# A change to a kernel

A Trainium2 kernel in raw Bass. Each change is traced through the code before it is run; then its result is given, and at the end why.

## The inputs

The reference program's inputs, by name, type and shape:

~~~text
x: float32 [8, 512, 512]
ctx_768: float32 [8, 512, 384]
mask_BxS2_bf1: bool [8, 512]
L0_attn_Wq: float32 [512, 1024]
L0_attn_bq: float32 [1024]
L0_attn_Wk: float32 [512, 1024]
L0_attn_bk: float32 [1024]
L0_attn_Wv: float32 [512, 1024]
L0_attn_bv: float32 [1024]
L0_attn_Wo: float32 [1024, 512]
L0_attn_bo: float32 [512]
L0_xattn_Wq: float32 [512, 512]
L0_xattn_Wk: float32 [384, 512]
L0_xattn_Wv: float32 [384, 512]
L0_xattn_Wo: float32 [512, 512]
L0_ffn_w_gate: float32 [1536, 512]
L0_ffn_w_up: float32 [1536, 512]
L0_ffn_w_down: float32 [512, 1536]
~~~

## The kernel

This version passes the check below. Parts that the changes do not touch are left out, as marked.

~~~python
from contextlib import ExitStack
import concourse.bass as bass
from concourse import mybir
F32 = mybir.dt.float32
F32R = mybir.dt.float32r
I16 = mybir.dt.int16
U16 = mybir.dt.uint16
U8 = mybir.dt.uint8
ALU = mybir.AluOpType
ACT = mybir.ActivationFunctionType
AX_X = mybir.AxisListType.X
AX_XY = mybir.AxisListType.XY
RMAX = bass.bass_isa.ReduceOp.max
P = 128
B, S, D, CD = 8, 512, 512, 384
T = B * S
DK = D // P
CK = CD // P
NT = S // P
NH = 16
HB = B // 2
HD = 64
HP = NH // 2
XD = D // NH
XG = D // P
FF = 1536
# ... lines 27 to 29 left out
EPS = 1e-5
# ... lines 31 to 38 left out
    def sb(self, name, shape, dt=F32):
        return self.ctx.enter_context(self.nc.sbuf_tensor(f"{self.tag}_{name}", shape, dt))
    def ps(self, name, shape, dt=F32):
        return self.ctx.enter_context(self.nc.psum_tensor(f"{self.tag}_{name}", shape, dt))
    def sem(self, name):
        self.sems.append(self.nc.alloc_semaphore(f"{self.tag}_{name}"))
        return self.sems[-1]
# ... lines 46 to 48 left out
def f32(ap):
    return ap.bitcast(F32)
def self_attention_stage(nc, env):
    ident, mhalf = env["ident"], env["minus_half"]
    o_raw, wsp, xd, x1d = env["o_raw"], env["w_split"], env["x"], env["x1"]
    weights = [env[n].rearrange("(k p) (m n) -> m p k n", p=P, n=P) for n in ("Wk", "Wq", "Wv")]
# ... lines 55 to 60 stand in the diff
    TR, AV = 5, 6
    EMPTY = (2, 6)
    PLAN = {True: {KM: (3, 3, 3, 3), QM: (0, 0, 0, 0, 6, 6), VM: (0, 0, 0, 0, 0, 0, 6, 6)},
            False: {KM: (5, 5, 2), QM: (0, 0, 3, 5, 4), VM: (0, 0, 0, 0, 0, 6, 6)}}
    with ExitStack() as ctx:
        sp = Space(nc, ctx, "sa")
        w_raw = sp.sb("w_raw", [P, 3, DK, P])
        wo_raw = sp.sb("wo_raw", [P, D])
        w = sp.sb("w", [P, 2, 3, 2, DK, P], F32R)
        wo_hi = sp.sb("wo_hi", [P, HP, D], F32R)
        wo_lo = sp.sb("wo_lo", [P, HP, D], F32R)
        b_raw = sp.sb("b_raw", [P, 2, HP])
        bias = sp.sb("bias", [P, 2, HP])
        bv = sp.sb("bv", [HD, NH])
        bo = sp.sb("bo", [P, D])
        xr = sp.sb("xr", [P, 2, D])
        xh = sp.sb("xh", [P, 2, DK, S], F32R)
        xl = sp.sb("xl", [P, 2, DK, S], F32R)
# ... lines 79 to 87 left out
        va = sp.sb("va", [P, 2, NT, 2, 2, HD], F32R)
# ... lines 89 to 94 left out
        osb = sp.sb("osb", [HD, 2, S])
        on = sp.sb("on", [P, 2, S])
        o = sp.sb("o", [P, HP, P])
        oh = sp.sb("oh", [P, HP, P], F32R)
        ol = sp.sb("ol", [P, HP, P], F32R)
        xb = sp.sb("xb", [P, 2, D])
        x1 = sp.sb("x1", [P, 2, D])
        xm = sp.sb("xm", [P, D])
        stats2 = sp.sb("stats2", [P, 6])
        mv2 = sp.sb("mv2", [P, 2])
        ve2 = sp.sb("ve2", [P, 1])
# ... lines 106 to 111 stand in the diff
        ov = sp.ps("ov", [P, S])
        ms = sp.ps("ms", [P, S])
        b_in = sp.sem("b_in")
        b_set = sp.sem("b_set")
        zeroed = sp.sem("zeroed")
# ... lines 117 to 133 left out
        pe_v = sp.sem("pe_v")
# ... lines 135 to 140 left out
        act_vt = sp.sem("act_vt")
        act_va = sp.sem("act_va")
        dve_vb = sp.sem("dve_vb")
        pe_st = sp.sem("pe_st")
        dve_mx = sp.sem("dve_mx")
        act_ex = sp.sem("act_ex")
# ... lines 147 to 150 left out
        dve_el = sp.sem("dve_el")
        pe_av = sp.sem("pe_av")
        act_ov = sp.sem("act_ov")
        dve_on = sp.sem("dve_on")
        on_out = [sp.sem(f"on_out{i}") for i in range(2)]
# ... lines 156 to 160 left out
        pe_op = sp.sem("pe_op")
        dve_x1 = sp.sem("dve_x1")
        x1_out = [sp.sem(f"x1_out{i}") for i in range(2)]
        dve_st2 = sp.sem("dve_st2")
        pool_rs2 = sp.sem("pool_rs2")
        dve_xm = sp.sem("dve_xm")
        pe_xo = sp.sem("pe_xo")
# ... lines 168 to 173 stand in the diff
            b, i = s // HP + 1, s % HP - 2 - late
            return NT * b + i if 0 <= i < NT and 0 < b < B else None
        def out_tile(s, late):
            b, i = s // HP - 1, s % HP - 2 - late
            return NT * b + i if 0 <= i < NT and 0 <= b < B - 1 else None
# ... lines 179 to 185 left out
        def _(e):
            def load_raw(n):
                if n:
                    e.wait_ge(dve_w, 3 * n)
                for m in range(3):
                    e.dma_start(w_raw[:, m], weights[m][n]).then_inc(w_in, 16)
            def load_out_weights(k):
                if k:
                    e.wait_ge(dve_wo, k)
                e.dma_start(wo_raw[:, :], env["Wo"][k * P:(k + 1) * P, :]).then_inc(wo_in, 16)
# ... lines 196 to 199 left out
            def load_split(n):
                e.wait_ge(pe_v, n - 1)
                e.wait_ge(w_out, 16 * min(HP, n - 1))
                e.dma_start(f32(w[:, n % 2]), wsp[n % HP]).then_inc(w_back[n % 2], 16)
            def load_x(j):
                if j >= 2:
                    e.wait_ge(dve_xn, j - 1)
                e.dma_start(xr[:, j % 2], xd[rows(j)]).then_inc(xr_in[j % 2], 16)
            def store_heads(n):
                b, p = n // HP, n % HP
                e.wait_ge(dve_on, 2 * n + 2)
                e.dma_start(o_raw[p, :, b * S:(b + 1) * S], on[:, n % 2]).then_inc(on_out[n % 2], 16)
            def load_heads(j):
                for i in range(2):
                    e.wait_ge(on_out[i], 16 * (HP // 2) * (j // NT + 1))
                if j:
                    e.wait_ge(pool_ol, j)
                e.dma_start(o[:, :, :], o_raw[:, :, rows(j)].rearrange("k p t -> p k t")).then_inc(o_in, 16)
            def load_residual(j):
# ... lines 219 to 224 stand in the diff
            def store_residual(j):
                e.wait_ge(dve_x1, j + 1)
                e.dma_start(x1d[rows(j)], x1[:, j % 2]).then_inc(x1_out[j % 2], 16)
            def store_transposed(j):
                e.wait_ge(act_xo, j + 1)
                e.dma_start(env["xn2_hi"][:, :, rows(j)], f32(xo[:, j % 2])).then_inc(xo_out[j % 2], 16)
                e.wait_ge(dve_xo, j + 1)
                e.dma_start(env["xn2_lo"][:, :, rows(j)], f32(xol[:, j % 2])).then_inc(xo_out[j % 2], 16)
# ... lines 233 to 237 left out
            e.dma_start(bv[:, :], env["bv"].rearrange("(h d) -> d h", d=HD), allow_slow_non_contiguous=True).then_inc(b_in, 16)
            e.dma_start(bo[:, :], env["bo"].rearrange("(a n) -> a n", a=1).partition_broadcast(P)).then_inc(b_in, 16)
# ... lines 240 to 242 left out
            for G, s, t in slots():
                if t == 0 and HP <= s + 2 < N:
                    load_split(s + 2)
                if t == 0 and 0 <= s < HP:
                    load_out_weights(s)
                if t == 0 and out_tile(s, 2) is not None:
                    store_transposed(out_tile(s, 2))
                if t == 1 and out_tile(s, -1) is not None:
                    load_heads(out_tile(s, -1))
                if t == 2 and out_tile(s, -1) is not None:
                    load_residual(out_tile(s, -1))
                if t == 3 and norm_tile(s, -1) is not None:
                    load_x(norm_tile(s, -1))
                if t == keys_at(s) and s + 1 < N:
                    double_key(s + 1, 0)
# ... lines 258 to 265 stand in the diff
                if t == 7 and 0 <= s and s + 2 < HP:
                    store_split(s + 2)
# ... lines 268 to 286 stand in the diff
            def split_weights(n, m):
                e.wait_ge(w_in, 48 * n + 48)
                if n >= 2:
                    e.wait_ge(pe_v, n - 1)
                nc.scalar.activation(w[:, n % 2, m, 0], w_raw[:, m], ACT.Copy,
                                     scale=SCALE if m == QM else 1.0).then_inc(act_w, 1)
            def split_out_weights(k):
                e.wait_ge(wo_in, 16 * k + 16)
                nc.scalar.activation(wo_hi[:, k], wo_raw[:, :], ACT.Copy).then_inc(act_wo, 1)
            def transposed_x(j):
                b, i = j // NT, j % NT
                e.wait_ge(pe_xt, j + 1)
                nc.scalar.activation(xh[:, b % 2, :, rows(i)], ms[:, :].rearrange("p (k t) -> p k t", t=P),
                                     ACT.Copy).then_inc(act_xh, 1)
            def high_key(n, h):
                e.wait_ge(pe_k, n + 1)
                nc.scalar.activation(ks[own[h], n % 2, h], pj[own[h], 0], ACT.Identity,
                                     bias=bias[own[h], 0, n % HP:n % HP + 1]).then_inc(act_k, 1)
            def high_query(n, h):
                e.wait_ge(pe_q, n + 1)
                nc.scalar.activation(qs[own[h], n % 2, h], pj[own[h], 1], ACT.Identity,
                                     bias=bias[own[h], 1, n % HP:n % HP + 1]).then_inc(act_q, 1)
            def value(n):
                e.wait_ge(pe_v, n + 1)
                if n:
                    e.wait_ge(pe_vt, n)
                nc.scalar.activation(vt[:, :], pj[:, 0], ACT.Copy).then_inc(act_vt, 1)
            def high_value(n):
# ... lines 315 to 317 left out
                nc.scalar.activation(va[:, n % 2, :, :, 0], pj[:, 1].rearrange("p (k h d) -> p k h d", h=2, d=HD),
                                     ACT.Copy).then_inc(act_va, 1)
            def exponent(u):
# ... lines 321 to 323 left out
                nc.scalar.activation(ex[:, u % U], st[:, u % 2], ACT.Exp, bias=nm[:, u % U:u % U + 1],
                                     accum_out=sums[:, u % U:u % U + 1]).then_inc(act_ex, 1)
            def high_exponent(v):
# ... lines 327 to 329 left out
                nc.scalar.activation(eh[:, v % 2], tr[:, v % 2], ACT.Copy).then_inc(act_eh, 1)
            def second_half(n, h):
                e.wait_ge(pe_av, U * n + NT * h + NT)
                if n:
                    e.wait_ge(dve_on, 2 * n + h - 1)
                nc.scalar.activation(osb[:, h], ov[HD:P, :], ACT.Copy).then_inc(act_ov, 1)
            def high_heads(j):
                e.wait_ge(o_in, 16 * j + 16)
                if j:
                    e.wait_ge(pe_op, j)
                nc.scalar.activation(oh[:, :, :], o[:, :, :], ACT.Copy).then_inc(act_oh, 1)
            def transposed_out(j):
                e.wait_ge(pe_xo, j + 1)
                if j >= 2:
# ... lines 344 to 349 stand in the diff
            e.wait_ge(b_set, 2)
            for m in range(3):
                split_weights(0, m)
            for i in range(NT):
# ... lines 354 to 356 left out
            for G, s, t in slots():
# ... lines 358 to 373 left out
                if t in (1, 3, 5) and 0 <= s and s + 2 < HP:
# ... lines 375 to 378 left out
                if t == 4 and out_tile(s, -1) is not None:
                    high_heads(out_tile(s, -1))
                if t == queries_at(s) and s + 1 < N:
                    high_query(s + 1, 0)
                if t == queries_at(s) + 1 and s + 1 < N:
# ... lines 384 to 394 stand in the diff
                e.wait_ge(act_w, 3 * n + m + 1)
                if m == QM:
                    nc.vector.scalar_tensor_tensor(w[:, n % 2, m, 1], w_raw[:, m], SCALE, f32(w[:, n % 2, m, 0]),
                                                   ALU.mult, ALU.subtract).then_inc(dve_w, 1)
                else:
                    nc.vector.tensor_tensor(w[:, n % 2, m, 1], w_raw[:, m], f32(w[:, n % 2, m, 0]),
                                            ALU.subtract).then_inc(dve_w, 1)
            def split_out_weights(k):
                e.wait_ge(act_wo, k + 1)
                nc.vector.tensor_tensor(wo_lo[:, k], wo_raw[:, :], f32(wo_hi[:, k]), ALU.subtract).then_inc(dve_wo, 1)
            def statistics(j):
                e.wait_ge(xr_in[j % 2], 16 * (j // 2) + 16)
                nc.vector.bn_stats(stats[:, :], xr[:, j % 2]).then_inc(dve_st, 1)
            def aggregate(j):
                e.wait_ge(dve_st, 3 * j + 1)
                nc.vector.bn_aggr(mv[:, j % 2], stats[:, :]).then_inc(dve_st, 1)
                e.wait_ge(dve_st, 3 * j + 2)
                nc.vector.tensor_scalar(ve[:, :], mv[:, j % 2, 1:2], EPS, None, ALU.add).then_inc(dve_st, 1)
            def normalised(j):
# ... lines 414 to 416 left out
                nc.vector.tensor_scalar(xn[:, :], xr[:, j % 2], mv[:, j % 2, 0:1], rstd[:, 0:1],
                                        ALU.subtract, ALU.mult).then_inc(dve_xn, 1)
            def low_x(j):
                b, i = j // NT, j % NT
                e.wait_ge(act_xh, j + 1)
                nc.vector.tensor_tensor(xl[:, b % 2, :, rows(i)], ms[:, :].rearrange("p (k t) -> p k t", t=P),
                                        f32(xh[:, b % 2, :, rows(i)]), ALU.subtract).then_inc(dve_xl, 1)
            def low_key(n, h):
                e.wait_ge(act_k, 2 * n + h + 1)
                nc.vector.scalar_tensor_tensor(kl[own[h], n % 2, h], pj[own[h], 0],
                                               bias[own[h], 0, n % HP:n % HP + 1], f32(ks[own[h], n % 2, h]),
                                               ALU.add, ALU.subtract).then_inc(dve_k, 1)
            def low_query(n, h):
                e.wait_ge(act_q, 2 * n + h + 1)
                nc.vector.scalar_tensor_tensor(qs[other[h], n % 2, h], pj[own[h], 1],
                                               bias[own[h], 1, n % HP:n % HP + 1], f32(qs[own[h], n % 2, h]),
                                               ALU.add, ALU.subtract).then_inc(dve_q, 1)
            def low_value(n):
                e.wait_ge(act_va, n + 1)
                nc.vector.tensor_tensor(va[:, n % 2, :, :, 1], pj[:, 1].rearrange("p (k h d) -> p k h d", h=2, d=HD),
                                        f32(va[:, n % 2, :, :, 0]), ALU.subtract).then_inc(dve_vb, 1)
            def maximum(u):
                e.wait_ge(pe_st, u + 1)
                nc.vector.tensor_reduce(nm[:, u % U:u % U + 1], st[:, u % 2], AX_X, ALU.max,
                                        negate=True).then_inc(dve_mx, 1)
            def reciprocal(u):
                e.wait_ge(act_ex, u + 1)
                nc.vector.reciprocal(rs[:, u % U:u % U + 1], sums[:, u % U:u % U + 1]).then_inc(dve_rs, 1)
            def low_exponent(v):
                e.wait_ge(act_eh, v + 1)
                nc.vector.tensor_tensor(el[:, v % 2], tr[:, v % 2], f32(eh[:, v % 2]), ALU.subtract).then_inc(dve_el, 1)
# ... lines 448 to 456 stand in the diff
                e.wait_ge(pool_xb, j + 1)
                if j >= 2:
                    e.wait_ge(x1_out[j % 2], 16 * (j // 2))
                nc.vector.tensor_tensor(x1[:, j % 2], acc, xb[:, j % 2], ALU.add).then_inc(dve_x1, 1)
            def out_statistics(j):
                e.wait_ge(dve_x1, j + 1)
                nc.vector.bn_stats(stats2[:, :], x1[:, j % 2]).then_inc(dve_st2, 1)
            def out_aggregate(j):
                e.wait_ge(dve_st2, 3 * j + 1)
                nc.vector.bn_aggr(mv2[:, :], stats2[:, :]).then_inc(dve_st2, 1)
                e.wait_ge(dve_st2, 3 * j + 2)
                nc.vector.tensor_scalar(ve2[:, :], mv2[:, 1:2], EPS, None, ALU.add).then_inc(dve_st2, 1)
            def out_normalised(j):
                e.wait_ge(pool_rs2, j + 1)
                if j:
                    e.wait_ge(pe_xo, j)
                nc.vector.tensor_scalar(xm[:, :], x1[:, j % 2], mv2[:, 0:1], rstd2[:, 0:1],
                                        ALU.subtract, ALU.mult).then_inc(dve_xm, 1)
            def low_out(j):
# ... lines 476 to 481 stand in the diff
                aggregate(i)
                if i == 0:
                    for m in range(3):
                        split_weights(0, m)
# ... lines 486 to 493 left out
            for G, s, t in slots():
# ... lines 495 to 502 left out
                if t == 4 and out_tile(s, 0) is not None:
                    residual(out_tile(s, 0), ms[:, :])
                if t == 5 and out_tile(s, 1) is not None:
                    low_out(out_tile(s, 1))
# ... lines 507 to 521 left out
                if t in (1, 3, 5) and 0 <= s and s + 2 < HP:
# ... lines 523 to 525 left out
                if t == 3 and out_tile(s, 1) is not None:
                    out_normalised(out_tile(s, 1))
                if t == 3 and norm_tile(s, 0) is not None:
                    normalised(norm_tile(s, 0))
                if t == 4 and out_tile(s, 0) is not None:
                    out_statistics(out_tile(s, 0))
                if t == 6 and out_tile(s, 0) is not None:
# ... lines 533 to 547 stand in the diff
                e.wait_ge(dve_st, 3 * j + 3)
                nc.gpsimd.tensor_tensor(rstd[:, :], ve[:, :], mhalf[:, 0:1], ALU.pow).then_inc(pool_rs, 1)
            def out_deviation(j):
                e.wait_ge(dve_st2, 3 * j + 3)
                nc.gpsimd.tensor_tensor(rstd2[:, :], ve2[:, :], mhalf[:, 0:1], ALU.pow).then_inc(pool_rs2, 1)
            def divide(u):
                e.wait_ge(dve_rs, u + 1)
                nc.gpsimd.tensor_scalar(ex[:, u % U], ex[:, u % U], rs[:, u % U:u % U + 1], 1.0,
                                        ALU.mult, ALU.mult).then_inc(pool_n, 1)
            def low_heads(j):
                e.wait_ge(act_oh, j + 1)
                nc.gpsimd.tensor_tensor(ol[:, :, :], o[:, :, :], f32(oh[:, :, :]), ALU.subtract).then_inc(pool_ol, 1)
# ... lines 560 to 565 stand in the diff
            for G, s, t in slots():
                if 0 <= G - 1 < U * N:
                    divide(G - 1)
                if t == 0 and out_tile(s, 0) is not None:
                    residual_bias(out_tile(s, 0))
                if t == 1 and norm_tile(s, 0) is not None:
                    deviation(norm_tile(s, 0))
                if t == 5 and out_tile(s, -1) is not None:
# ... lines 574 to 584 stand in the diff
            def bank_free():
                if issued["x"]:
                    e.wait_ge(dve_xl, issued["x"])
                if issued["out"]:
                    e.wait_ge(dve_xo, issued["out"])
                if issued["product"]:
                    e.wait_ge(dve_x1, issued["product"])
            def transpose_x(j):
                bank_free()
                e.wait_ge(dve_xn, j + 1)
                for k in range(DK):
                    last = nc.tensor.transpose(ms[:, rows(k)], xn[:, rows(k)], ident[:, :])
                last.then_inc(pe_xt, 1)
                issued["x"] += 1
            def transpose_out(j):
                bank_free()
                e.wait_ge(dve_xm, j + 1)
                for k in range(DK):
                    last = nc.tensor.transpose(ms[:, rows(k)], xm[:, rows(k)], ident[:, :])
                last.then_inc(pe_xo, 1)
                issued["out"] += 1
            def projection(n, m, bank):
                b = n // HP
                passes = [(part, xx) for part, xx in ((0, xh), (1, xh), (0, xl))]
                for i, (part, xx) in enumerate(passes):
                    for k in range(DK):
                        yield nc.tensor.matmul(pj[:, bank], w[:, n % 2, m, part, k], xx[:, b % 2, k],
                                               start=(i == 0 and k == 0), stop=(i == 2 and k == DK - 1))
            def start_projection(n, m):
                if m == KM:
                    if n < HP:
                        e.wait_ge(act_w, 3 * n + 3)
                        e.wait_ge(dve_w, 3 * n + 3)
                    else:
                        e.wait_ge(w_back[n % 2], 16 * ((n - HP) // 2) + 16)
                    if n % HP == 0:
                        e.wait_ge(act_xh, NT * (n // HP) + NT)
                        e.wait_ge(dve_xl, NT * (n // HP) + NT)
                    if n:
                        e.wait_ge(act_vt, n)
                elif m == QM:
                    if n:
                        e.wait_ge(act_va, n)
                        e.wait_ge(dve_vb, n)
# ... lines 629 to 632 left out
            def value_tiles(n):
                e.wait_ge(act_vt, n + 1)
                e.wait_ge(act_q, 2 * n + 2)
                e.wait_ge(dve_q, 2 * n + 2)
                for kt in range(NT):
                    last = nc.tensor.transpose(pj[:, 1, rows(kt)], vt[:, rows(kt)], ident[:, :])
                last.then_inc(pe_vt, 1)
            def scores(u):
# ... lines 641 to 647 left out
                if u >= 2:
                    e.wait_ge(act_ex, u - 1)
                nc.tensor.matmul(st[:, u % 2], qs[:, n % 2, h, rows(qt)], ks[:, n % 2, h], start=True, stop=False)
                nc.tensor.matmul(st[:, u % 2], qs[:, n % 2, h, rows(qt)], kl[:, n % 2, h], start=False,
                                 stop=True).then_inc(pe_st, 1)
            def turn(v):
# ... lines 654 to 656 left out
                if v >= 2:
                    e.wait_ge(dve_el, v - 1)
                for qt in range(NT):
                    last = nc.tensor.transpose(tr[:, v % 2, rows(qt)], ex[:, (first + qt) % U, rows(kt)], ident[:, :])
                last.then_inc(pe_tr, 1)
            def product(v):
                n, h, kt = v // U, v % U // NT, v % NT
                e.wait_ge(dve_el, v + 1)
                if kt == 0:
                    e.wait_ge(dve_vb, n + 1)
                    if v:
                        e.wait_ge(dve_on, 2 * n + h)
                values = va[:, n % 2, kt, h].rearrange("p a d -> p (a d)")
                nc.tensor.matmul(ov[:, :], values, eh[:, v % 2], start=(kt == 0), stop=False)
                nc.tensor.matmul(ov[:, :], values, el[:, v % 2], start=False, stop=(kt == NT - 1)).then_inc(pe_av, 1)
            def out_product(j, acc):
                e.wait_ge(act_oh, j + 1)
                e.wait_ge(pool_ol, j + 1)
                for k in range(HP):
# ... lines 676 to 681 stand in the diff
            work = {}
            for G, s, t in slots():
                if 0 <= G < U * N:
                    scores(G)
                if 0 <= G - TR < U * N:
                    turn(G - TR)
                if s + 1 < N:
                    plan = PLAN[out_tile(s, 0) is not None]
                    for m, done in ((KM, pe_k), (QM, pe_q), (VM, pe_v)):
# ... lines 691 to 693 left out
                        for _ in range(count):
                            last = next(work[m])
                        if count and t == len(plan[m]) - 1:
                            last.then_inc(done, 1)
                if t < 4 and out_tile(s, 0) is not None:
                    if t == 0:
                        bank_free()
                        work["out"] = out_product(out_tile(s, 0), ms[:, :])
                    for _ in range(6):
                        last = next(work["out"])
                    if t == 3:
                        last.then_inc(pe_op, 1)
                        issued["product"] += 1
                if t == 0 and 0 <= s < N:
                    value_tiles(s)
                if 0 <= G - AV < U * N:
                    product(G - AV)
                if t == 4 and out_tile(s, 1) is not None:
# ... lines 712 to 727 stand in the diff
    KT = CTX_TILES if final else HP
    heads = 4 if final else 2
    width = P // heads
    parts = 2 if final else 1
    cut = P // (KT * heads)
    RW = T // cut
    rcp = env[f"{name}_rcp"]
    x_in = env["x1"] if final else env["x"]
    x_out = env["x2"] if final else env["x1"]
    wo = env["Wo2" if final else "Wo"].rearrange("(k p) n -> p k n", p=P)
    RING = 4
    LW = 2
    CPT = KT // NT
    TILES = B * NT
    xt_out = [env["xn3"]] if final else [env["xn2_hi"], env["xn2_lo"]]
    OUTS = 16 * len(xt_out)
    with ExitStack() as ctx:
        sp = Space(nc, ctx, f"{name}p")
        w_raw = sp.sb("w_raw", [P, 2, LW, D])
# ... lines 747 to 757 left out
        oh = sp.sb("oh", [P, 2, KT, S], F32R)
        ol = sp.sb("ol", [P, 2, KT, S], F32R)
        xin = sp.sb("xin", [P, 2, NT, D])
        x1 = sp.sb("x1", [P, 2, NT, D])
# ... lines 762 to 766 left out
        xo = sp.sb("xo", [P, 2, DK, S], F32 if final else F32R)
        if not final:
            xol = sp.sb("xol", [P, 2, DK, S], F32R)
            bo = sp.sb("bo", [1, D])
# ... lines 771 to 774 left out
        pt = sp.ps("pt", [P, 2, DK, P])
# ... lines 776 to 793 left out
        dve_x1 = sp.sem("dve_x1")
        x1_out = [sp.sem(f"x1_out{i}") for i in range(2)]
# ... lines 796 to 801 left out
        xo_out = [sp.sem(f"xo_out{i}") for i in range(2)]
# ... lines 803 to 808 left out
        def load_o(e, n):
            c, k, g = n % RING, n % KT, n // KT
            at = slice(g * S, (g + 1) * S)
# ... lines 812 to 814 left out
            else:
                e.dma_start(o[:, c, 0], env["o_raw"][k + 1, :, at]).then_inc(chunk_in[c], 16)
# ... lines 817 to 821 left out
        def _(e):
            flat = env[f"{name}_flat"]
            e.dma_start(sums[:, :], flat).then_inc(sums_in, 16)
            for n in range(KT // LW):
# ... lines 826 to 828 left out
                e.dma_start(w_raw[:, n % 2], wo[:, n * LW:(n + 1) * LW]).then_inc(w_in[n % 2], 16)
# ... lines 830 to 882 left out
        def _(e):
            def high(n):
# ... lines 885 to 895 left out
            def store_residual(g):
                e.wait_ge(dve_x1, NT * g + NT)
                e.dma_start(xs_out[g], x1[:, g % 2]).then_inc(x1_out[g % 2], 16)
            def store_transposed(g):
                at = slice(g * S, (g + 1) * S)
                e.wait_ge(act_xo, NT * g + NT)
                e.dma_start(xt_out[0][:, :, at], xo[:, g % 2].bitcast(F32)).then_inc(xo_out[g % 2], 16)
                if not final:
                    e.wait_ge(dve_xl, NT * g + NT)
                    e.dma_start(xt_out[1][:, :, at], f32(xol[:, g % 2])).then_inc(xo_out[g % 2], 16)
# ... lines 906 to 929 left out
        def _(e):
# ... lines 931 to 936 left out
            def low(n):
# ... lines 938 to 940 left out
            def residual(j):
                g, t = j // NT, j % NT
                e.wait_ge(pe_acc, j + 1)
                if t == 0:
                    e.wait_ge(xin_in[g % 2], 16 * (g // 2) + 16)
                    if g >= 2:
                        e.wait_ge(x1_out[g % 2], 16 * (g // 2))
                nc.vector.tensor_tensor(x1[:, g % 2, t], acc[:, j % 2], xin[:, g % 2, t], ALU.add).then_inc(dve_x1, 1)
# ... lines 949 to 1013 left out
        def _(e):
# ... lines 1015 to 1020 left out
            def product(i):
# ... lines 1022 to 1025 left out
                for k in range(KT):
# ... lines 1027 to 1031 left out
                    last = nc.tensor.matmul(acc[:, i % 2], l, w_hi[:, k], start=False,
                                            stop=(final and k == KT - 1))
                if not final:
                    last = nc.tensor.matmul(acc[:, i % 2], ones2[:, :], bo2[:, :], start=False, stop=True)
                last.then_inc(pe_acc, 1)
            def transposes(j):
# ... lines 1038 to 1041 left out
                for k in range(DK):
                    last = nc.tensor.transpose(pt[:, j % 2, k], xn[:, j % 2, k * P:(k + 1) * P], ident[:, :])
# ... lines 1044 to 1059 left out
        sp = Space(nc, ctx, "mk")
# ... lines 1061 to 1080 left out
def cross_attention_stage(nc, env):
    ident, ident_r = env["ident"], env["ident_r"]
    c_raw, c_sums = env["c_raw"], env["c_sums"]
    SCALE = XD ** -0.5
    HS = 4
    U = HS * NT
    N = B * XG
    LM, LA, AV = 2, 8, 3
    EX, EL, RING = 4, 3, 3
    VW = 2 * XD + 2
# ... lines 1091 to 1098 left out
    with ExitStack() as ctx:
        sp = Space(nc, ctx, "ca")
        w_raw = sp.sb("w_raw", [P, 2, D])
# ... lines 1102 to 1120 left out
        osb = sp.sb("osb", [VW, 2, S])
        pj = sp.ps("pj", [P, 2, S])
        st = sp.ps("st", [P, 2, S])
        mx = sp.ps("mx", [P, 2, S])
        ov = sp.ps("ov", [P, S])
        ms = sp.ps("ms", [P, S])
# ... lines 1127 to 1138 left out
        pe_v = sp.sem("pe_v")
# ... lines 1140 to 1153 left out
        act_ex = sp.sem("act_ex")
# ... lines 1155 to 1185 left out
        def _(e):
# ... lines 1187 to 1229 left out
            def outputs(n, j):
                b, g = n // XG, n % XG
                at = slice(b * S, (b + 1) * S)
# ... lines 1233 to 1337 left out
        def _(e):
            def low_context(j):
                e.wait_ge(act_ch, j + 1)
                at = (slice(None), slice(None), cols(j % NT))
# ... lines 1342 to 1437 left out
        def _(e):
            issued = {"context": 0, "value": 0, "row": 0}
            def bank_free():
                if issued["context"]:
                    e.wait_ge(dve_cl, issued["context"])
                if issued["value"]:
                    e.wait_ge(dve_vl, issued["value"])
                if issued["row"]:
                    e.wait_ge(act_mr, issued["row"])
            def transpose_context(j):
# ... lines 1448 to 1452 left out
                for k in range(CK):
                    last = nc.tensor.transpose(ms[:, cols(k)], cr[:, j % NT, cols(k)], ident[:, :])
# ... lines 1455 to 1490 left out
            def max_rows(n):
                bank_free()
                e.wait_ge(dve_mx, U * n + U)
                for qt in range(NT):
                    last = nc.tensor.matmul(ms[0:HS, cols(qt)], negm[:, n % 2, qt], ident_r[:, :], start=True, stop=True)
# ... lines 1496 to 1523 left out
            for G, s, t in slots():
# ... lines 1525 to 1531 left out
                if n < N:
# ... lines 1533 to 1536 left out
                    for name, plan, done in (("k", KPASS, pe_k), ("q", QPASS, pe_q)):
                        for _ in range(plan[t] if t < len(plan) else 0):
                            last = next(work[name])
                        if t == len(plan) - 1:
                            last.then_inc(done, 1)
                for i, plan in enumerate(VPASS):
# ... lines 1543 to 1546 left out
                    for _ in range(plan[t]):
                        last = next(work["v"])
# ... lines 1549 to 1566 left out
        sp = Space(nc, ctx, f"{sc.name}_sc")
# ... lines 1568 to 1581 left out
def quantise_input_stage(nc, env):
    xh, xl, sc = env["xq_hi"], env["xq_lo"], env["x_scale"]
    with ExitStack() as ctx:
        sp = Space(nc, ctx, "qx")
# ... lines 1586 to 1600 left out
        def _(e):
            e.sem_inc(dve_q, 2)
            with e.Fori(0, B // 2) as g2:
                for u in range(2):
                    g = 2 * g2 + u
                    at = bass.ds(g * S, S)
# ... lines 1607 to 1650 left out
def gate_up_stage(nc, env, name):
    xh, xl, ident = env["xq_hi"], env["xq_lo"], env["ident"]
# ... lines 1653 to 1659 left out
    PIECES = T // W2
    BANKS = 4
    with ExitStack() as ctx:
        sp = Space(nc, ctx, name)
        w_raw = sp.sb("w_raw", [P, 2, D])
# ... lines 1665 to 1734 left out
        def _(e):
            def transposes(n, u):
                e.wait_ge(dve_q, deq.STEPS * n + deq.STEPS)
                for k in range(DK):
                    last = nc.tensor.transpose(pt[:, u, k], wd[:, u, k * P:(k + 1) * P], ident[:, :])
                last.then_inc(pe_tr, 1)
            transposes(0, 0)
            with e.Fori(0, FT // 2) as j2:
                for u in range(2):
# ... lines 1744 to 1746 left out
                    for b in range(B):
# ... lines 1748 to 1751 left out
                        for n, (ww, xx) in enumerate(((w_hi, xh), (w_lo, xh), (w_hi, xl))):
                            for k in range(DK):
                                last = nc.tensor.matmul(acc[:, bank], ww[:, u, k], xx[:, k, b * S:(b + 1) * S],
# ... lines 1755 to 1757 left out
        def _(e):
            def high(n, u):
# ... lines 1760 to 1789 left out
        def _(e):
            def low(n, u):
# ... lines 1792 to 1838 left out
def multiply_stage(nc, env):
    ssc, usc, osc = env["silu_scale"], env["up_scale"], env["prod_scale"]
    W = 2 * S
    PIECES = T // W
    TOTAL = FT * PIECES
    ident, w_hi, w_lo = env["ident"], env["wd_hi"], env["wd_lo"]
# ... lines 1845 to 1849 left out
    with ExitStack() as ctx:
        sp = Space(nc, ctx, "mul")
# ... lines 1852 to 1858 left out
        w_raw = sp.sb("w_raw", [P, 2, FF])
# ... lines 1860 to 1875 left out
        def _(e):
            def load(m):
                j, at = m // PIECES, slice(m % PIECES * W, (m % PIECES + 1) * W)
# ... lines 1879 to 1893 left out
        def _(e):
            def high(j, q):
# ... lines 1896 to 1908 left out
        def _(e):
            def low(j, q):
# ... lines 1911 to 1933 left out
        def _(e):
            for j in range(HT):
# ... lines 1936 to 1938 left out
                for q in range(QUADS):
                    for k in range(4):
                        i = 4 * q + k
                        last = nc.tensor.transpose(acc[:, q, k * P:(k + 1) * P],
                                                   wd[:, j % 2, i * P:(i + 1) * P], ident[:, :])
                    last.then_inc(pe_tr, 1)
def down_stage(nc, env):
# ... lines 1946 to 1950 left out
    with ExitStack() as ctx:
        sp = Space(nc, ctx, "dn")
# ... lines 1953 to 1959 left out
        oh = sp.sb("oh", [P, RING, S], F32R)
        ol = sp.sb("ol", [P, RING, S], F32R)
        xb = sp.sb("xb", [P, 2, NT, D])
# ... lines 1963 to 1982 left out
        def _(e):
            with e.Fori(0, B // 2) as g2:
                for u in range(2):
                    g = 2 * g2 + u
                    for k in range(FT):
                        c = k % RING
                        at = bass.ds(g * S, S)
# ... lines 1990 to 2081 left out
    sp = Space(nc, ctx, "top")
    env["ident"] = ident = sp.sb("ident", [P, P])
# ... lines 2084 to 2124 left out
    env = dict(zip(_ENV, args))
# ... lines 2126 to 2134 left out
        env[name] = nc.dram_tensor(name, shape, F32, kind="Internal").ap()
# ... lines 2136 to 2160 left out
~~~

## The check

Each version is built for the chip and then run in the instruction-level simulator with its race detector on. The run must end, and the outputs must be finite and agree with the reference within bounds. A version can fail by a data race, a semaphore race, a deadlock, NaN or inf, wrong values, a read of memory that it has not written, or a refusal by the build. The simulator fills memory that was never written with NaN and refuses most reads of bytes that still belong to an earlier tile.

## Change 1, to the kernel above

~~~diff
--- before.py
+++ after.py
@@ -55,6 +55,8 @@
     KM, QM, VM = 0, 1, 2
     SCALE = HD ** -0.5
     N = B * HP
+    LAST = N - HP
+    DONE = LAST // HP * NT
     U = 8
     own = (slice(0, HD), slice(HD, P))
     other = (slice(HD, P), slice(0, HD))
@@ -106,6 +108,10 @@
         rstd2 = sp.sb("rstd2", [P, 1])
         xo = sp.sb("xo", [P, 2, DK, P], F32R)
         xol = sp.sb("xol", [P, 2, DK, P], F32R)
+        stats3 = sp.sb("stats3", [P, NT, 6])
+        mv3 = sp.sb("mv3", [P, NT, 2])
+        ve3 = sp.sb("ve3", [P, NT])
+        rstd3 = sp.sb("rstd3", [P, NT])
         pj = sp.ps("pj", [P, 2, S])
         st = sp.ps("st", [P, 2, S])
         tr = sp.ps("tr", [P, 2, S])
@@ -168,6 +174,30 @@
         act_xo = sp.sem("act_xo")
         dve_xo = sp.sem("dve_xo")
         xo_out = [sp.sem(f"xo_out{i}") for i in range(2)]
+        act_th = sp.sem("act_th")
+        pool_tl = sp.sem("pool_tl")
+        dve_tl = sp.sem("dve_tl")
+        res_in = sp.sem("res_in")
+        pool_res = sp.sem("pool_res")
+        pe_top = sp.sem("pe_top")
+        dve_tx = sp.sem("dve_tx")
+        dve_tst = sp.sem("dve_tst")
+        pool_trs = sp.sem("pool_trs")
+        dve_tn = sp.sem("dve_tn")
+        pe_tt = sp.sem("pe_tt")
+        act_tt = sp.sem("act_tt")
+        dve_tt = sp.sem("dve_tt")
+        tail_out = sp.sem("tail_out")
+        flat = lambda tile: tile.rearrange("p k t -> p (k t)")
+        tail_raw = [flat(w_raw[:, m]) for m in range(3)] + [wo_raw[:, :], xr[:, 0], xr[:, 1], on[:, 0], on[:, 1]]
+        tail_low = [(xh if p < DK else xl)[:, 0, p % DK] for p in range(HP)]
+        tail_high = [flat(w[:, p // 6, p % 6 // 2, p % 2]) for p in range(HP)]
+        tail_acc = [pj[:, 0], pj[:, 1], ms[:, :], st[:, 0]]
+        tail_x = [xb[:, 0], xb[:, 1], x1[:, 0], x1[:, 1]]
+        tail_norm = [xm[:, :], xr[:, 0], xr[:, 1], on[:, 0]]
+        tail_turn = [tr[:, 0], tr[:, 1], st[:, 1], ov[:, :]]
+        tail_xo = [xo[:, 0], xo[:, 1], oh[:, 0:DK], oh[:, DK:2 * DK]]
+        tail_xol = [xol[:, 0], xol[:, 1], ol[:, 0:DK], ol[:, DK:2 * DK]]
         block = ctx.enter_context(nc.Block())
         rows = lambda j: slice(j * P, (j + 1) * P)
         def norm_tile(s, late):
@@ -219,6 +249,12 @@
                 if j >= 2:
                     e.wait_ge(dve_x1, j - 1)
                 e.dma_start(xb[:, j % 2], xd[rows(j)]).then_inc(xb_in[j % 2], 16)
+            def load_residuals():
+                e.wait_ge(dve_x1, DONE)
+                for i in range(2):
+                    e.wait_ge(x1_out[i], 16 * (DONE // 2))
+                for i in range(NT):
+                    e.dma_start(tail_x[i], xd[rows(NT * (B - 1) + i)]).then_inc(res_in, 16)
             def double_key(n, h):
                 e.wait_ge(act_k, 2 * n + h + 1)
                 e.dma_start(f32(ks[other[h], n % 2, h]), f32(ks[own[h], n % 2, h])).then_inc(kd_in[n % 2], 16)
@@ -258,8 +294,10 @@
                     double_key(s + 1, 1)
                 if t == 6 and out_tile(s, 0) is not None:
                     store_residual(out_tile(s, 0))
-                if t == 7 and 0 < s <= N:
+                if t == 7 and 0 < s <= LAST:
                     store_heads(s - 1)
+                if t == 1 and s == N - 2:
+                    load_residuals()
                 if t == 7 and s == -1:
                     store_split(0)
                     store_split(1)
@@ -268,19 +306,18 @@
                 if t == 7 and s + 3 < HP:
                     load_raw(s + 3)
             for i in range(NT):
-                load_heads(NT * (B - 1) + i)
-                load_residual(NT * (B - 1) + i)
-                if i:
-                    store_residual(NT * (B - 1) + i - 1)
-                if i >= 2:
-                    store_transposed(NT * (B - 1) + i - 2)
-            store_residual(T // P - 1)
-            store_transposed(T // P - 2)
-            store_transposed(T // P - 1)
+                at = rows(NT * (B - 1) + i)
+                e.wait_ge(dve_tx, i + 1)
+                e.dma_start(x1d[at], tail_x[i]).then_inc(tail_out, 16)
+                e.wait_ge(act_tt, i + 1)
+                e.dma_start(env["xn2_hi"][:, :, at], f32(tail_xo[i])).then_inc(tail_out, 16)
+                e.wait_ge(dve_tt, i + 1)
+                e.dma_start(env["xn2_lo"][:, :, at], f32(tail_xol[i])).then_inc(tail_out, 16)
             for i in range(2):
-                e.wait_ge(on_out[i], 16 * (N // 2))
-                e.wait_ge(x1_out[i], 16 * (T // P // 2))
-                e.wait_ge(xo_out[i], 32 * (T // P // 2))
+                e.wait_ge(on_out[i], 16 * (LAST // 2))
+                e.wait_ge(x1_out[i], 16 * (DONE // 2))
+                e.wait_ge(xo_out[i], 32 * (DONE // 2))
+            e.wait_ge(tail_out, 16 * 3 * NT)
             e.wait_ge(w_out, 16 * HP)
         @block.scalar
         def _(e):
@@ -344,6 +381,17 @@
                     e.wait_ge(xo_out[j % 2], 32 * (j // 2))
                 nc.scalar.activation(xo[:, j % 2], ms[:, :].rearrange("p (k t) -> p k t", t=P),
                                      ACT.Copy).then_inc(act_xo, 1)
+            def tail_heads(p):
+                e.wait_ge(dve_on, 2 * (LAST + p) + 2)
+                e.wait_ge(pe_v, N)
+                nc.scalar.activation(tail_high[p], tail_raw[p], ACT.Copy).then_inc(act_th, 1)
+            def tail_transposed(i):
+                e.wait_ge(pe_tt, i + 1)
+                e.wait_ge(pe_op, DONE)
+                if i < 2:
+                    e.wait_ge(xo_out[i], 32 * (DONE // 2))
+                nc.scalar.activation(tail_xo[i], tail_turn[i].rearrange("p (k t) -> p k t", t=P),
+                                     ACT.Copy).then_inc(act_tt, 1)
             e.wait_ge(b_in, 64)
             nc.scalar.activation(bias[:, 0], b_raw[:, 0], ACT.Copy).then_inc(b_set, 1)
             nc.scalar.activation(bias[:, 1], b_raw[:, 1], ACT.Copy, scale=SCALE).then_inc(b_set, 1)
@@ -384,11 +432,13 @@
                     high_query(s + 1, 1)
                 if t == 7 and 0 <= s < HP:
                     split_out_weights(s)
+                if s == N - 1 and t < HP - 2:
+                    tail_heads(t)
+                if s == N - 1 and t == 7:
+                    tail_heads(HP - 2)
+            tail_heads(HP - 1)
             for i in range(NT):
-                high_heads(NT * (B - 1) + i)
-                if i:
-                    transposed_out(NT * (B - 1) + i - 1)
-            transposed_out(T // P - 1)
+                tail_transposed(i)
         @block.vector
         def _(e):
             def split_weights(n, m):
@@ -448,9 +498,15 @@
             def heads(n, h):
                 head = 2 * (n % HP) + h
                 e.wait_ge(act_ov, 2 * n + h + 1)
-                if n >= 2:
-                    e.wait_ge(on_out[n % 2], 16 * (n // 2))
-                nc.vector.scalar_tensor_tensor(on[own[h], n % 2], ov[0:HD, :], bv[:, head:head + 1], osb[:, h],
+                if n >= LAST:
+                    to = tail_raw[n - LAST][own[h]]
+                    if n >= N - 2:
+                        e.wait_ge(on_out[n % 2], 16 * (LAST // 2))
+                else:
+                    to = on[own[h], n % 2]
+                    if n >= 2:
+                        e.wait_ge(on_out[n % 2], 16 * (n // 2))
+                nc.vector.scalar_tensor_tensor(to, ov[0:HD, :], bv[:, head:head + 1], osb[:, h],
                                                ALU.add, ALU.add).then_inc(dve_on, 1)
             def residual(j, acc):
                 e.wait_ge(pe_op, j + 1)
@@ -476,6 +532,29 @@
                 e.wait_ge(act_xo, j + 1)
                 nc.vector.tensor_tensor(xol[:, j % 2], ms[:, :].rearrange("p (k t) -> p k t", t=P),
                                         f32(xo[:, j % 2]), ALU.subtract).then_inc(dve_xo, 1)
+            def tail_residual(i):
+                e.wait_ge(pe_top, i + 1)
+                e.wait_ge(pool_res, i + 1)
+                nc.vector.tensor_tensor(tail_x[i], tail_acc[i], tail_x[i], ALU.add).then_inc(dve_tx, 1)
+            def tail_statistics(i):
+                e.wait_ge(dve_tx, i + 1)
+                nc.vector.bn_stats(stats3[:, i], tail_x[i]).then_inc(dve_tst, 1)
+                e.wait_ge(dve_tst, 3 * i + 1)
+                nc.vector.bn_aggr(mv3[:, i], stats3[:, i]).then_inc(dve_tst, 1)
+                e.wait_ge(dve_tst, 3 * i + 2)
+                nc.vector.tensor_scalar(ve3[:, i:i + 1], mv3[:, i, 1:2], EPS, None, ALU.add).then_inc(dve_tst, 1)
+            def tail_normalised(i):
+                e.wait_ge(pool_trs, i + 1)
+                if i == 0:
+                    e.wait_ge(pe_xo, DONE)
+                nc.vector.tensor_scalar(tail_norm[i], tail_x[i], mv3[:, i, 0:1], rstd3[:, i:i + 1],
+                                        ALU.subtract, ALU.mult).then_inc(dve_tn, 1)
+            def tail_low_out(i):
+                e.wait_ge(act_tt, i + 1)
+                if i < 2:
+                    e.wait_ge(xo_out[i], 32 * (DONE // 2))
+                nc.vector.tensor_tensor(tail_xol[i], tail_turn[i].rearrange("p (k t) -> p k t", t=P),
+                                        f32(tail_xo[i]), ALU.subtract).then_inc(dve_tt, 1)
             nc.vector.memset(f32(kl[:]), 0.0).then_inc(zeroed, 1)
             for i in range(NT):
                 statistics(i)
@@ -533,15 +612,18 @@
                     out_aggregate(out_tile(s, 0))
                 if t == 7 and 0 <= s < HP:
                     split_out_weights(s)
-            for i in range(NT):
-                j = NT * (B - 1) + i
-                residual(j, pj[:, i % 2])
-                out_statistics(j)
-                out_aggregate(j)
-                out_normalised(j)
-                if i:
-                    low_out(j - 1)
-            low_out(T // P - 1)
+            e.wait_ge(act_th, HP)
+            nc.vector.tensor_tensor(tail_low[HP - 1], tail_raw[HP - 1], f32(tail_high[HP - 1]),
+                                    ALU.subtract).then_inc(dve_tl, 1)
+            for i in range(NT + 2):
+                if i < NT:
+                    tail_residual(i)
+                if 0 < i <= NT:
+                    tail_normalised(i - 1)
+                if i < NT:
+                    tail_statistics(i)
+                if i >= 2:
+                    tail_low_out(i - 2)
         @block.gpsimd
         def _(e):
             def deviation(j):
@@ -560,6 +642,16 @@
             def residual_bias(j):
                 e.wait_ge(xb_in[j % 2], 16 * (j // 2) + 16)
                 nc.gpsimd.tensor_tensor(xb[:, j % 2], xb[:, j % 2], bo[:, :], ALU.add).then_inc(pool_xb, 1)
+            def tail_bias(i):
+                e.wait_ge(res_in, 16 * NT)
+                nc.gpsimd.tensor_tensor(tail_x[i], tail_x[i], bo[:, :], ALU.add).then_inc(pool_res, 1)
+            def tail_low_heads(p):
+                e.wait_ge(act_th, p + 1)
+                nc.gpsimd.tensor_tensor(tail_low[p], tail_raw[p], f32(tail_high[p]),
+                                        ALU.subtract).then_inc(pool_tl, 1)
+            def tail_deviation(i):
+                e.wait_ge(dve_tst, 3 * i + 3)
+                nc.gpsimd.tensor_tensor(rstd3[:, i:i + 1], ve3[:, i:i + 1], mhalf[:, 0:1], ALU.pow).then_inc(pool_trs, 1)
             for i in range(NT):
                 deviation(i)
             e.wait_ge(b_in, 64)
@@ -574,11 +666,14 @@
                     low_heads(out_tile(s, -1))
                 if t == 7 and out_tile(s, 0) is not None:
                     out_deviation(out_tile(s, 0))
+                if s == N - 2 and t >= NT:
+                    tail_bias(t - NT)
+                if s == N - 1 and 0 < t < HP - 1:
+                    tail_low_heads(t - 1)
+                if s == N and t == 0:
+                    tail_low_heads(HP - 2)
             for i in range(NT):
-                j = NT * (B - 1) + i
-                low_heads(j)
-                residual_bias(j)
-                out_deviation(j)
+                tail_deviation(i)
         @block.tensor
         def _(e):
             issued = {"x": 0, "out": 0, "product": 0}
@@ -676,6 +771,35 @@
                     for i, (a, ww) in enumerate(((oh, wo_hi), (oh, wo_lo), (ol, wo_hi))):
                         yield nc.tensor.matmul(acc, a[:, k], ww[:, k], start=(k == 0 and i == 0),
                                                stop=(k == HP - 1 and i == 2))
+            def tail_product(i, k):
+                e.wait_ge(act_th, k + 1)
+                if k == HP - 1:
+                    e.wait_ge(dve_tl, 1)
+                else:
+                    e.wait_ge(pool_tl, k + 1)
+                if k == 0 and i == 0:
+                    e.wait_ge(act_vt, N)
+                if k == 0 and i == 1:
+                    e.wait_ge(act_va, N)
+                    e.wait_ge(dve_vb, N)
+                if k == 0 and i == 2:
+                    bank_free()
+                if k == 0 and i == 3:
+                    e.wait_ge(act_ex, U * N)
+                high, low = tail_high[k][:, rows(i)], tail_low[k][:, rows(i)]
+                for p, (a, ww) in enumerate(((high, wo_hi), (high, wo_lo), (low, wo_hi))):
+                    last = nc.tensor.matmul(tail_acc[i], a, ww[:, k], start=(k == 0 and p == 0),
+                                            stop=(k == HP - 1 and p == 2))
+                if k == HP - 1:
+                    last.then_inc(pe_top, 1)
+            def tail_transposes(i):
+                e.wait_ge(dve_tn, i + 1)
+                e.wait_ge(dve_el, U * N)
+                e.wait_ge(act_ex, U * N)
+                e.wait_ge(dve_on, 2 * N)
+                for k in range(DK):
+                    last = nc.tensor.transpose(tail_turn[i][:, rows(k)], tail_norm[i][:, rows(k)], ident[:, :])
+                last.then_inc(pe_tt, 1)
             for i in range(NT):
                 transpose_x(i)
             e.wait_ge(b_set, 2)
@@ -712,16 +836,19 @@
                     transpose_out(out_tile(s, 1))
                 if t == 6 and norm_tile(s, 0) is not None:
                     transpose_x(norm_tile(s, 0))
+                if s == N - 1 and t >= 2:
+                    for i in range(2):
+                        tail_product(i, t - 2)
+                if s == N and t < HP - 2:
+                    for i in range(2, NT):
+                        tail_product(i, t)
+                if s == N and t == HP - 2:
+                    for i in range(NT):
+                        tail_product(i, t)
             for i in range(NT):
-                j = NT * (B - 1) + i
-                if i >= 2:
-                    e.wait_ge(dve_x1, j - 1)
-                for last in out_product(j, pj[:, i % 2]):
-                    pass
-                last.then_inc(pe_op, 1)
-                if i:
-                    transpose_out(j - 1)
-            transpose_out(T // P - 1)
+                tail_product(i, HP - 1)
+            for i in range(NT):
+                tail_transposes(i)
 def output_stage(nc, env, name):
     ident, mhalf = env["ident"], env["minus_half"]
     final = name == "c"
~~~

### Trace

1. The hunks, in order.
- Constants LAST and DONE; with B=8, HP=8 and NT=4, N=64, LAST=56 and DONE=28.
- New SBUF tiles stats3, mv3, ve3 and rstd3.
- New semaphores, act_th to tail_out, and alias lists over w_raw, wo_raw, xr, on, xh, xl, w, xb, x1, xm, xo, xol, oh, ol and the PSUM tiles pj, ms, st, tr, ov.
- Sync: `load_residuals`, store_heads only to s=56, load_residuals at s=62 t=1, a new tail of stores and final waits.
- ACT: `tail_heads`, `tail_transposed`.
- DVE: `heads` retargeted for n>=56, plus the tail residual, statistics, normalise and low functions.
- Pool: tail_bias, tail_low_heads, tail_deviation.
- PE: tail_product, tail_transposes. The old per-tile tail loops go, on every engine.

2. Constants. `out_tile(s, late)` gives b = s//8-1, i = s%8-2-late, valid for b<7. At late 0, s=58..61 gives tiles 24..27; at late 1, s=59..62; at late 2, s=60..63. So 28 tiles finish in the main loop and DONE=28 agrees. x1_out[i] gets 14 stores each, 224 = 16*(28//2). xo_out[i] gets 28 stores, 448 = 32*14. on_out[i] gets 28, 448 = 16*(56//2). The counts close.

3. Heads into aliases. n=56 writes w_raw[:,0], n=59 wo_raw, n=60 and 61 xr, n=62 and 63 on. Raw weights are loaded and split only up to s=7. xr is last read by normalised(31), reached by norm_tile with b=s//8+1<8, so s<=55; PE's transpose_x(31) waits for its dve_xn, ACT waits for pe_xt, and DVE waits for act_xh in low_x(31) before these heads. on for n=62, 63 waits on_out at 448, all stores drained. Each tail_raw[p] half has shape [64,512], as ov[0:HD] has. This place closes.

4. tail_high on w and tail_low on xh/xl. tail_high[7]=w[:,1,0,1], six 512-column slices per first index, distinct for p=0..7. ACT waits `pe_v` at 64, so every projection has read w. tail_low takes index 0 of xh/xl, while batch 7 uses index 1; act_th follows pe_v in any case. The w_split stores belong to early heads and later reloads depend on w_out. It closes.

5. Can the last head chain wait in a circle? product(v) for n=62 ends at v=503, G=509, s=63 t=5. tail_heads(6) stands at s=63 t=7 on ACT and needs dve_on 126. tail_heads(7) stands after the loop and needs 128, from product 511 at G=517, s=64 t=5. PE's tail_product(i, 6) stands at s=64 t=6 after that product, and k=7 after the loop. Pool's tail_low_heads(6) at s=64 t=0 needs act_th 7, whose heads come from s=63. DVE's own p=7 waits act_th 8 after its loop. No cycle in the printed lines.

6. PSUM accumulators. pj[:,0] waits act_vt 64, pj[:,1] waits act_va and dve_vb 64, ms calls bank_free, st[:,0] waits act_ex 512, which follows the maximum through the bias nm. Each is a 512-column fp32 tile, 2 KiB, one bank and one open group, so the Trainium skill's PSUM page warning about two groups' first_mm in one bank is not met. ov, tr and st[:,1] are reused for transposes after dve_on 128, dve_el 512 and act_ex 512. It closes.

7. Tail normalise. tail_norm[0]=xm waits pe_xo 28. xr and on[:,0] hold tail_raw 4, 5, 6, whose readers ACT and Pool precede pe_top through act_th and pool_tl; tail_normalised follows pe_top via dve_tx, dve_tst, pool_trs. oh and ol aliases are last read by out_product(27); pe_op 28 is awaited by ACT, and DVE follows act_tt. Pool's tensor_tensor operands are all SBUF. It closes.

8. tail_x is `[xb[:, 0], xb[:, 1], x1[:, 0], x1[:, 1]]`, filled by DMA in load_residuals at s=62 t=1. Guards: `e.wait_ge(dve_x1, DONE)` and x1_out at 224 each. Readers of xb: residual(26), residual(27), both complete at dve_x1 28. Those two are covered.

9. Who else reads x1? The stores (covered by x1_out), `bn_stats(stats2[:, :], x1[:, j % 2])`, and `nc.vector.tensor_scalar(xm[:, :], x1[:, j % 2], ...)` in out_normalised. For j=27 the slot is x1[:,1], which is tail_x[3]. residual(27) and out_statistics(27) run at s=61 t=4, but out_normalised runs at `t == 3 and out_tile(s, 1)`: 62%8-2-1=3, tile 27, so s=62 t=3.

10. Is out_normalised(27) before the DMA by another road? Sync's earlier waits: at s=62 t=0 store_transposed(26), needing act_xo 27 and dve_xo 27. low_out(26) is at s=61 t=5 on DVE, still ahead of s=62 t=3. load_heads and load_residual at late -1 are None at s=62 (i=5). double_key(62) at s=61 needs act_k 126, from PE's projection, before transpose_out(27) at s=62 t=4. No wait on dve_xm 28 or pe_xo 28 is printed before the DMA. x1_out shows only that the store finished reading. out_normalised(26), slot 0, sits at s=61 t=3, before low_out(26), so tail_x[2] is covered. Only tail_x[3] is open.

11. In the old code the next writer of x1[:,1] was residual(29) on DVE, which waits for pe_op 30, signalled by PE after its wait for dve_xm 28 in transpose_out(27); moving the writer to a DMA that waits for neither loses that order. The DMA can be issued once DVE has finished s=61 t=5 and the store has drained, while the normalising read waits for pool_rs2 28 and stands about six slots later. The DMA page of the Trainium skill puts the fixed cost near 2 µs, so an early landing is plausible and xm would then hold values from the raw residual.

12. Weighing: deadlock, bounds and PSUM banks close on the printed lines. What remains is an unordered DMA write of x1[:,1] against the DVE read in out_normalised(27). Wrong values could follow from it, but the race detector meets the unordered pair first. The forecast is a data race in SBUF.

Verdict before the run: it fails with a data race (chance of passing: 5 in 100).

### Result

The version failed with a data race.

~~~text
RaceCondition: Single-core race (core 0)
READ(sa_x1) without proper synchronization with prior op WRITE(sa_x1) that updates sa_res_in to 64, but this READ only waited on sa_res_in >= 0. The prior op is SDMA packets on HWDGE queue of SP (qSPDynamicHW) engines 0,1,2,3,4,5,6,7,8,9,10,11,12,13,14,15 (#458 on engine 0).
Prior Instruction I-1121 :  SP DMACopy out=[dt.float32@sa_x1_set+512:[[1024, 128], [1, 512]]] in=[dt.float32@in_x_dram_set+2031616:[[512, 128], [1, 512]]] queue=qSPDynamicHW mode=Copy oob_is_err=True cce_op=AluOpType.bypass single_packet=False ant_dge_precooked=True  update:S[sa_res_in]+=16
Current Instruction I-10660 : DVE TensorScalarPtr wait:S[sa_pe_xo]>=27 out=[dt.float32@sa_xm_set:[[512, 128], [1, 512]]] in=[dt.float32@sa_x1_set+512:[[1024, 128], [1, 512]], dt.float32@sa_mv2_set:[[2, 128], [1, 1]], dt.float32@sa_rstd2_set:[[1, 128], [1, 1]]] op0=AluOpType.subtract reverse0=False op1=AluOpType.mult reverse1=False apply_transpose=False is_tensor_scalar_addr=False is_scalar_tensor_tensor=False is_tensor_tensor_scan=False negate_second_output=False  update:S[sa_dve_xm]++1
~~~

## Trying a fix

Steps 9 to 11 found this fault. I-1121 is the SP load of `tail_x[3]`, `sa_x1_set+512`, which takes `sa_res_in` to 64; I-10660 is `out_normalised(27)`, whose `sa_pe_xo` wait of 27 matches j=27. `load_residuals` needs `dve_xm` at 28.

~~~diff
--- before.py
+++ after.py
@@ -252,4 +252,5 @@
             def load_residuals():
                 e.wait_ge(dve_x1, DONE)
+                e.wait_ge(dve_xm, DONE)
                 for i in range(2):
                     e.wait_ge(x1_out[i], 16 * (DONE // 2))
~~~

`dve_xm` reaches 28 only when `out_normalised(27)` has finished, so the load comes after its read of `x1[:, 1]`. SP now waits from s=62 t=1 for DVE at t=3. That DVE work needs neither the key copies of n=63 nor Pool's slots from t=4, where `tail_bias` waits, so no circle appears on the printed lines. A second race in the many aliases, hidden by this one, is the main risk. Chance of passing: 88 in 100.

The patched version passed the check.

The pass confirms that completion of `out_normalised(27)` was the missing order and that the head chain still ends in the simulator; it was not run on a chip. The patch cures the fault. It gives up the overlap of all four loads with DVE's work up to s=62 t=3, though only `tail_x[3]` needed the wait. `e.wait_ge(dve_x1, DONE)` is now implied by the new wait. The forecast found no circle on the printed lines only: `slots()` and parts of the loops are left out, so that finding also rested on lines not shown.

## Why change 1 failed

The deciding rule is that a DMA that overwrites a buffer must be ordered after the completion of every earlier read of it. It rests on the message and on the Trainium skill's overview, by which engines run in parallel and synchronise only through semaphores. Before the change `residual(29)` waited for `pe_op` at 30, which PE signals after its wait for `dve_xm` at 28, and that kept it behind the read. A chip can be harmed: if the DMA lands first, `xm` is normalised from raw x. That was not run.

The trace in hindsight. Steps 9 to 11 decided it and hold: they name the read, the slot and the early DMA. The counts of step 2 hold too. Step 8 names only the residuals as readers of `xb`; `residual_bias` on Pool reads and writes it as well, but `residual` waits on `pool_xb`, so `dve_x1` at 28 covers that too. Step 10 says that no ordering wait is "printed", and some sync lines and `slots()` are left out; the message confirms the gap. Step 5's finding of no cycle also leaned on unseen lines; the patched version keeps those head and product chains and ended in the simulator. Its pass supports steps 3, 4, 6 and 7 for the checker only. That the DMA would really land early, step 11, was not run on a chip.

To carry over. When the next write of a buffer moves to a DMA or to another engine, list every remaining reader of that slot and check that the write is ordered after the completion of each; a wait on the producer or on the store covers only that access and what it is itself ordered after.
